# Graph attention network on 1354 nodes, 64 features

A Trainium2 kernel in raw Bass, and a series of changes to it. Each change is traced through the code, then its result is given.

The kernel runs its graph layers over 1354 nodes held as 11 tiles of 128 partitions. The scalar engine turns adjacency rows into bf16, the tensor engine transposes them, and the scalar and vector engines write them to `AT`, which then drives the neighbour sums and the attention masks. In the eight-head layer each head passes over the 11 tiles: the scalar engine starts the scores and takes exponentials, the vector engine picks and applies the leaky slope, and the tensor engine weighs `VST` rows into `ACC`. The per-head values come from `values` matmuls in PSUM banks, which `vall_copy` drains into `VALL`. The engines are ordered by explicit counting semaphores such as `val_mm`, `vall_sb`, `row_mm` and `z_ready`.

## The inputs

The reference program's inputs, by name, type and shape:

~~~text
x: float32 [1354, 64]
adj: int32 [1354, 1354]
L0_gnn_fc_w: float32 [128, 64]
L0_gnn_fc_b: float32 [64]
L0_gnn_attn_w: float32 [64, 1]
L0_gnn_attn_b: float32 [1]
L2_gnn_Qw: float32 [64, 512]
L2_gnn_Qb: float32 [512]
L2_gnn_Kw: float32 [64, 512]
L2_gnn_Kb: float32 [512]
L2_gnn_Vw: float32 [64, 512]
L2_gnn_Vb: float32 [512]
L2_gnn_a: float32 [8, 1024, 8]
L2_gnn_Pw: float32 [512, 64]
L2_gnn_Pb: float32 [64]
L3_gnn_W: float32 [64, 64]
L3_gnn_a: float32 [128, 1]
~~~

## The kernel

This version passes the check below. Parts that the changes do not touch are left out, as marked.

~~~python
from contextlib import ExitStack
import numpy as np
import concourse.bass as bass
from concourse import mybir
from concourse.alu_op_type import AluOpType as ALU
ACT = mybir.ActivationFunctionType
F32 = mybir.dt.float32
BF16 = mybir.dt.bfloat16
I32 = mybir.dt.int32
U16 = mybir.dt.uint16
X_AXIS = mybir.AxisListType.X
P = 128
N, D = 1354, 64
T = -(-N // P)
NP = T * P
LAST = N - (T - 1) * P
H = 8
DH = H * D
EPS = 1e-5
CHUNKS = [(c, min(512, N - c)) for c in range(0, N, 512)]
PADDED = [(c, min(512, NP - c)) for c in range(0, NP, 512)]
HALF = N // 2
GROUPS = [(0, 4), (4, 8), (8, T)]
SKEW = 2
W0 = 3 * D + 1
W2 = D + 1
W3 = D + 3
STAGES = 5
TA = 7
def rows_of(t):
    return LAST if t == T - 1 else P
def graph_kernel(nc, x, adj, fc_w, fc_b, attn_w, attn_b, Qw, Qb, Kw, Kb, Vw, Vb, a, Pw, Pb, W, a3, out, a0_rows):
    with ExitStack() as ctx:
        def sb(name, shape, dt=F32):
            return ctx.enter_context(nc.sbuf_tensor(name, shape, dt))
        def sem(name):
            return ctx.enter_context(nc.semaphore(name))
        AT = sb("AT", [P, T, NP], BF16)
        Z = sb("Z", [P, T, N])
        Zflat = Z[:, :, :].rearrange("p t n -> p (t n)")
        AN_WORDS = T * NP // 2
        AN = Zflat[:, 0:AN_WORDS].bitcast(BF16).rearrange("p (t n) -> p t n", t=T)
        STAGE = Zflat[:, AN_WORDS:AN_WORDS + STAGES * N].bitcast(I32).rearrange("p (s n) -> p s n", s=STAGES)
        X = [sb(f"X{i}", [P, T, D]) for i in range(3)]
        X.append(X[0])
        XS = [sb(f"XS{i}", [P, T, W0], BF16) for i in range(2)]
        RES = sb("RES", [P, T, D])
        Y = sb("Y", [P, T, D])
        CEN = sb("CEN", [P, T, D])
        SQ = sb("SQ", [P, T, D])
        STAT = sb("STAT", [P, 8, T])
        XT = sb("XT", [W2, NP])
        NUMT = sb("NUMT", [W2, NP])
        TERMS = sb("TERMS", [P, N], BF16)
        PICK0 = sb("PICK0", [P, P], BF16)
        LHS1 = sb("LHS1", [P, H, NP], BF16)
        SEL = sb("SEL", [P, 2, H], BF16)
        SELF = sb("SELF", [P, 2, H])
        ROW0 = [sb(f"ROW0_{i}", [P, N]) for i in range(2)]
        VST = [sb(f"VST{i}", [P, T, W2]) for i in range(2)]
        B0 = sb("B0", [P, T, H])
        NEGC = sb("NEGC", [P, H])
        AB = Z[0:4 * H, T - 1, :]
        R1 = Z[0:4 * H, T - 2, :]
        MID = Z[0:4 * H, T - 3, :].bitcast(BF16)[:, 0:N]
        WH = sb("WH", [P, T, W3])
        BACK = WH[:, :, 0:W2]
        IDF = sb("IDF", [P, P])
        IDB = sb("IDB", [P, P], BF16)
        ONES = sb("ONES", [P, P])
        QS, KS = ROW0[0][0:W2, 0:DH], ROW0[0][0:W2, DH:2 * DH]
        VS = ROW0[1][0:W2, 0:DH]
        QKT = ROW0[1][:, DH:DH + 8 * W2].rearrange("p (c d) -> p c d", d=W2)
        VWT = VST[0][0:D, 0:H, :]
        PWS = VST[1][0:D, 0:H, 0:D]
        AW = sb("AW", [P, 8, 2, H])
        W32 = sb("W32", [W2, 4 * H])
        VP = sb("VP", [W2, DH])
        VALL = sb("VALL", [P, T, DH])
        W3S = sb("W3S", [W2, W3])
        A3 = sb("A3", [D, 2])
        WT = sb("WT", [D, D])
        WA3 = sb("WA3", [D, 2])
        FREP = sb("FREP", [D, P])
# ... lines 85 to 87 left out
        NEIGH = sb("NEIGH", [P, D])
        ATW = sb("ATW", [P, D])
        ATB = sb("ATB", [P, 1])
        PBB = sb("PBB", [P, D])
        SC = sb("SC", [P, 3, T])
        WROW = sb("WROW", [P, T])
        MX = sb("MX", [4 * H, 4])
        MXR = sb("MXR", [4 * H, P])
        G2 = sb("G2", [P, 3, 2 * H])
        RDEN = sb("RDEN", [P, T])
        NRM = sb("NRM", [P, T, D])
# ... lines 99 to 105 left out
        PS = ctx.enter_context(nc.psum_tensor("PS", [P, 8, 512], F32))
        PSflat = PS[:, :, :].rearrange("p b n -> p (b n)")
        PSN = PSflat[:, 0:3072].rearrange("p (t n) -> p t n", n=256)
        PSTR = PSflat[:, 3072:4096].bitcast(BF16)
        ACC = PSflat[:, 0:N]
        ZP = PSflat[:, 1536:1536 + N]
        MISC = PSflat[:, 3072:4096]
        def two_banks(bank, width):
            return (PS[:, bank, 0:TA * width].rearrange("p (t n) -> p t n", n=width),
                    PS[:, bank + 1, 0:(T - TA) * width].rearrange("p (t n) -> p t n", n=width),
                    lambda t: PS[:, bank + t // TA, t % TA * width:t % TA * width + width])
        VA, VB, v_block = two_banks(6, W2)
        def vall_bank(t):
            return 1 if t == 0 else 6 + t % 2
        def group_bank(bank, n, width):
            tiles = GROUPS[n][1] - GROUPS[n][0]
            return PS[:, bank + n, 0:tiles * width].rearrange("p (t n) -> p t n", n=width)
        x_in, w_in, wb_in = sem("x_in"), sem("w_in"), sem("wb_in")
        adj_in = [sem(f"adj_in{t}") for t in range(T)]
# ... lines 125 to 151 left out
        def _(sp):
# ... lines 153 to 155 left out
            for t in range(T):
                if t >= STAGES:
                    sp.wait_ge(an_ready, t - STAGES + 1)
                sp.dma_start(STAGE[0:rows_of(t), t % STAGES, :], adj[t * P:t * P + rows_of(t), :]).then_inc(adj_in[t], 16)
            sp.wait_ge(lhs_set, H)
            for n, (c, w) in enumerate(CHUNKS):
                for s, ready in enumerate((hi_ready, mid_ready, lo_ready)):
                    sp.wait_ge(ready, n + 1)
                    sp.dma_start(LHS1[96 + s:97 + s, :, c:c + w], TERMS[32 * s + 3 * H:32 * s + 4 * H, c:c + w]).then_inc(b1_in, 16)
            sp.wait_ge(hi_ready, len(CHUNKS))
            sp.dma_start(a0_rows[:, :], AB[0:H, :]).then_inc(a0_out, 16)
            sp.wait_ge(a0_out, 16)
            for h in range(1, H):
                if h >= 2:
# ... lines 170 to 172 left out
            for n, (lo, hi) in enumerate(GROUPS):
                whole = min(hi, T - 1)
                sp.wait_ge(x_ready, 3 * len(GROUPS) + n + 1)
                sp.dma_start(out[lo * P:whole * P, :].rearrange("(t p) d -> p t d", p=P), Y[:, lo:whole, :]).then_inc(out_done, 16)
            sp.dma_start(out[(T - 1) * P:N, :], Y[0:LAST, T - 1, :]).then_inc(out_done, 16)
            sp.wait_ge(out_done, (len(GROUPS) + 1) * 16)
        @block.gpsimd
        def _(pool):
            count = {}
            def alone(ins, signal):
                count[signal.name] = count.get(signal.name, 0) + 1
                ins.then_inc(signal, 1)
                pool.wait_ge(signal, count[signal.name])
# ... lines 186 to 189 left out
            alone(nc.gpsimd.tensor_copy(IDB[:, :], IDF[:, :]), idents)
            alone(nc.gpsimd.memset(XT[D:W2, :], 1.0), consts)
            alone(nc.gpsimd.memset(XS[0][:, :, W0 - 1:W0], 1.0), consts)
            alone(nc.gpsimd.memset(AN[:, :, N:NP], 0.0), an_pads)
            alone(nc.gpsimd.memset(AN[:, T - 1, 0:N], 1.0), an_pads)
            for k in range(2):
                alone(nc.gpsimd.tensor_tensor(SELF[:, k, :], IDF[:, k * H:(k + 1) * H], IDF[:, 32 + k * H:32 + (k + 1) * H], ALU.add), sel_step)
                alone(nc.gpsimd.tensor_tensor(SEL[:, k, :], SELF[:, k, :], IDF[:, 64 + k * H:64 + (k + 1) * H], ALU.add), sel_step)
            for dst, weight, bias in ((QS, Qw, Qb), (KS, Kw, Kb), (VS, Vw, Vb)):
                pool.dma_start(dst[0:D, :], weight).then_inc(w_in, 16)
                pool.dma_start(dst[D:W2, :], bias.unsqueeze(0)).then_inc(w_in, 16)
            pool.dma_start(PWS[:, :, :], Pw.rearrange("(h d) o -> d h o", d=D)).then_inc(w_in, 16)
            pool.dma_start(A3[:, 0:1], a3[0:D, :]).then_inc(w_in, 16)
# ... lines 203 to 205 left out
            pool.dma_start(PBB[:, :], Pb.partition_broadcast(P)).then_inc(pb_in, 16)
            alone(nc.gpsimd.memset(W3S[:, :], 0.0), w3_zero)
            pool.dma_start(W3S[0:D, 0:D], W).then_inc(w_in, 16)
            alone(nc.gpsimd.memset(W3S[D:W2, D:D + 1], 1.0), consts)
            alone(nc.gpsimd.memset(TERMS[96:P, :], 1.0), terms_set)
            alone(nc.gpsimd.tensor_copy(PICK0[:, :], SEL[:, 0, 0:1].to_broadcast([P, P])), terms_set)
            for n in range(4 * len(GROUPS)):
                if n == len(GROUPS):
                    pool.wait_ge(fold_mm, 1)
                    for values in VST:
                        alone(nc.gpsimd.memset(values[:, :, D:W2], 1.0), val_ones)
                if n == 2 * len(GROUPS):
                    for t in range(T):
                        pool.wait_ge(vall_sb, t + 1)
                        alone(nc.gpsimd.tensor_copy(VST[0][:, t, 0:D], VALL[:, t, 0:D]), v0_set)
                    count[num_added.name] = 1
# ... lines 222 to 230 left out
        def _(act):
            act.dma_start(FC1[0:D, :], fc_w[0:D, :]).then_inc(wb_in, 16)
            act.dma_start(FC1[D:W2, :], fc_b.unsqueeze(0)).then_inc(wb_in, 16)
            act.dma_start(FC2[:, :], fc_w[D:2 * D, :]).then_inc(wb_in, 16)
            act.dma_start(ATW[:, :], attn_w.rearrange("d o -> (d o)").partition_broadcast(P)).then_inc(atw_in, 16)
            act.dma_start(ATB[:, :], attn_b.partition_broadcast(P)).then_inc(atw_in, 16)
            act.wait_ge(x0t_mm, 1)
            nc.scalar.activation(XT[0:D, :], PSflat[0:D, 0:NP], ACT.Copy).then_inc(x0t_sb, 1)
            act.wait_ge(an_pads, 2)
            for t in range(T):
                if t == 4:
                    act.wait_ge(score_dif, 1)
                    nc.scalar.activation(WROW[:, :], SC[:, 2, :], ACT.Exp).then_inc(score_exp, 1)
                act.wait_ge(adj_in[t], 16)
                nc.scalar.activation(AN[0:rows_of(t), t, 0:N], STAGE[0:rows_of(t), t % STAGES, :], ACT.Copy).then_inc(an_ready, 1)
                if t >= T - H:
                    h = t - (T - H)
                    act.wait_ge(sel_step, 4)
                    nc.scalar.activation(LHS1[:, h, :], SEL[:, 1, h:h + 1].to_broadcast([P, NP]), ACT.Copy).then_inc(lhs_set, 1)
                if t >= 1:
                    act.wait_ge(at_mm, t)
                    nc.scalar.activation(AT[:, 8:T, (t - 1) * P:t * P], PSTR[:, 8 * P:T * P].rearrange("p (j i) -> p j i", i=P), ACT.Copy).then_inc(at_hi, 1)
            act.wait_ge(at_mm, T)
            nc.scalar.activation(AT[:, 8:T, (T - 1) * P:NP], PSTR[:, 8 * P:T * P].rearrange("p (j i) -> p j i", i=P), ACT.Copy).then_inc(at_hi, 1)
            act.wait_ge(wts_mm, 1)
            nc.scalar.activation(QKT[:, 0:4, :], PS[:, 6, 0:4 * W2].rearrange("p (c d) -> p c d", d=W2), ACT.Copy)
# ... lines 257 to 262 left out
            nc.scalar.activation(W32[:, :], PS[0:W2, 3, 0:4 * H], ACT.Copy)
            nc.scalar.activation(W3S[0:D, D + 1:D + 2], PS[0:D, 3, 65:66], ACT.Copy)
            nc.scalar.activation(W3S[0:D, D + 2:D + 3], PS[0:D, 3, 64:65], ACT.Copy)
            nc.scalar.activation(WA3[:, :], PS[0:D, 3, 64:66], ACT.Copy)
            nc.scalar.activation(VP[:, :], PS[0:W2, 6, :], ACT.Copy).then_inc(fold_sb, 1)
            def xt_copy(layer, n):
                lo, hi = GROUPS[n]
                act.wait_ge(xt_mm, layer * len(GROUPS) + n + 1)
                nc.scalar.activation(XT[0:D, lo * P:hi * P], PS[0:D, 6 + n % 2, 0:(hi - lo) * P], ACT.Copy).then_inc(xt_sb, 1)
            def vall_copy(lo, hi):
                for t in range(lo, hi):
                    act.wait_ge(val_mm, t + 1)
                    nc.scalar.activation(VALL[:, t, :], PS[:, vall_bank(t), :], ACT.Copy).then_inc(vall_sb, 1)
            def ab_copy(n):
                c, w = CHUNKS[n]
                act.wait_ge(ab_mm, n + 1)
                nc.scalar.activation(AB[:, c:c + w], PS[0:4 * H, 0, 0:w], ACT.Copy)
                nc.scalar.activation(TERMS[0:32, c:c + w], PS[0:4 * H, 0, 0:w], ACT.Copy).then_inc(hi_ready, 1)
            def mid_copy(n):
                c, w = CHUNKS[n]
                act.wait_ge(r1_ready, n + 1)
                nc.scalar.activation(TERMS[32:64, c:c + w], R1[:, c:c + w], ACT.Copy).then_inc(mid_ready, 1)
            def back_copy(h):
                act.wait_ge(num_mm, h + 1)
                act.wait_ge(num_added, h + 1)
                nc.scalar.activation(BACK[:, 0:TA, :], VA, ACT.Copy)
                nc.scalar.activation(BACK[:, TA:T, :], VB, ACT.Copy).then_inc(back_sb, 1)
            def val_copy(h, par):
                nc.scalar.activation(VST[par][:, :, 0:D], VALL[:, :, bass.ds(h * D, D)], ACT.Copy).then_inc(val_sb, 1)
            def z0(h, t, par, reused):
                if t == 0 and reused:
                    act.wait_ge(row_in, 16 * h)
                if reused:
                    act.wait_ge(p_used, (h - 1) * T + t + 1)
                act.sem_inc(waits_done, 1)
                nc.scalar.activation(Z[:, t, :], ROW0[par][:, :], ACT.Identity, bias=B0[:, t, bass.ds(h, 1)]).then_inc(z0_ready, 1)
            def exp(h, t):
                act.wait_ge(leaky_ready, h * T + t + 1)
                act.sem_inc(waits_done, 1)
                nc.scalar.activation(Z[:, t, :], Z[:, t, :], ACT.Exp, bias=NEGC[:, bass.ds(h, 1)]).then_inc(p_ready, 1)
            def sums_copy(h):
                for n, (c, w) in enumerate(CHUNKS):
                    act.wait_ge(acc_mm, 3 * h + n + 1)
                    nc.scalar.activation(NUMT[:, c:c + w], ACC[0:W2, c:c + w], ACT.Copy).then_inc(acc_sb, 1)
            def head(h, par, first, last):
                for t in range(T):
                    if t < T - 1:
                        z0(h, t + 1, par, not first)
                    elif not last:
                        z0(h + 1, 0, 1 - par, True)
                    if t == 3 and not first:
                        sums_copy(h - 1)
                    if t >= 2:
                        exp(h, t - 2)
                    elif not first:
                        exp(h - 1, T - 2 + t)
                    if t == 1 and not first:
                        val_copy(h, par)
                    if first and t < T - 2:
                        vall_copy(t + 2, t + 3)
                    if first:
                        if t == 0:
                            act.wait_ge(guards, 1)
                    if t == 5 and not first:
                        back_copy(h - 1)
            xt_copy(0, 0)
            ab_copy(0)
            xt_copy(0, 1)
            ab_copy(1)
            mid_copy(0)
            vall_copy(0, 1)
            xt_copy(0, 2)
            ab_copy(2)
            mid_copy(1)
            mid_copy(2)
            for half, src in enumerate((MISC, PSflat[:, 512:])):
                act.wait_ge(row_mm, half + 1)
                nc.scalar.activation(ROW0[0][:, half * HALF:(half + 1) * HALF], src[:, 0:HALF], ACT.Copy).then_inc(row_sb, 1)
            act.wait_ge(row_sb, 2)
            act.wait_ge(a0_out, 16)
            act.wait_ge(b0_sb, 1)
            z0(0, 0, 0, False)
            vall_copy(1, 2)
            act.wait_ge(val_ones, len(VST))
            head(0, 0, True, False)
            with act.Fori(0, H // 2 - 1) as pair:
                head(2 * pair + 1, 1, False, False)
                head(2 * pair + 2, 0, False, False)
# ... lines 351 to 354 left out
            def wh_copy(n):
                lo, hi = GROUPS[n]
                act.wait_ge(wh_mm, n + 1)
                nc.scalar.activation(WH[:, lo:hi, :], group_bank(3, n, W3), ACT.Copy).then_inc(wh_sb, 1)
            xt_copy(1, 0)
            xt_copy(1, 1)
# ... lines 361 to 367 left out
            for n, (c, w) in enumerate(CHUNKS):
                act.wait_ge(f_mm, n + 1)
                nc.scalar.activation(R3[:, c:c + w], ACC[:, c:c + w], ACT.Exp, bias=C3[:, 1:2], scale=0.8).then_inc(r3_exp, 1)
            for n, (c, w) in enumerate(CHUNKS):
                lo, hi = GROUPS[n]
                act.wait_ge(acc3_mm, n + 1)
                nc.scalar.activation(NUMT[:, c:c + w], ZP[0:W2, c:c + w], ACT.Copy).then_inc(acc3_sb, 1)
                act.wait_ge(elu_in, n + 1)
                nc.scalar.activation(SQ[:, lo:hi, :], CEN[:, lo:hi, :], ACT.Exp).then_inc(elu_exp, 1)
        @block.vector
        def _(dve):
            done = [0]
            chain = sem("dve_chain")
            def link(ins):
                done[0] += 1
                ins.then_inc(chain, 1)
                dve.wait_ge(chain, done[0])
            def wide(ap, n):
                return ap.unsqueeze(2).to_broadcast([P, n, D])
            def thirds(src, dst, lo, hi):
                link(nc.vector.tensor_copy(dst[:, lo:hi, 0:D], src[:, lo:hi, :]))
                link(nc.vector.tensor_tensor(RES[:, lo:hi, :], src[:, lo:hi, :], dst[:, lo:hi, 0:D], ALU.subtract))
                link(nc.vector.tensor_copy(dst[:, lo:hi, D:2 * D], RES[:, lo:hi, :]))
                return nc.vector.tensor_tensor(dst[:, lo:hi, 2 * D:3 * D], RES[:, lo:hi, :], dst[:, lo:hi, D:2 * D], ALU.subtract)
            def tick(ins):
                done[0] += 1
                ins.then_inc(chain, 1)
                return done[0]
            norms = [0]
            def row_sum(src, stat, lo, hi):
                return nc.vector.tensor_reduce(STAT[:, stat, lo:hi], src[:, lo:hi, :], X_AXIS, ALU.add)
            def centre(src, lo, hi):
                return nc.vector.scalar_tensor_tensor(CEN[:, lo:hi, :], wide(STAT[:, 0, lo:hi], hi - lo), -1.0 / D, src[:, lo:hi, :], ALU.mult, ALU.add)
            def square(lo, hi):
                return nc.vector.tensor_tensor(SQ[:, lo:hi, :], CEN[:, lo:hi, :], CEN[:, lo:hi, :], ALU.mult)
            def variance(lo, hi):
                return nc.vector.tensor_scalar(STAT[:, 2, lo:hi], STAT[:, 4, lo:hi], 1.0 / D, EPS, ALU.mult, ALU.add)
            def var_of(src, lo, hi):
                link(row_sum(src, 0, lo, hi))
                link(centre(src, lo, hi))
                link(square(lo, hi))
                link(row_sum(SQ, 4, lo, hi))
                variance(lo, hi).then_inc(var_ready, 1)
            def scaled(dst, lo, hi):
                norms[0] += 1
                dve.wait_ge(rstd_ready, norms[0])
                return nc.vector.tensor_tensor(dst[:, lo:hi, :], CEN[:, lo:hi, :], wide(STAT[:, 3, lo:hi], hi - lo), ALU.mult)
            def sum_thirds(dst, lo, hi):
                link(nc.vector.tensor_reduce(dst[:, lo:hi, :], PSN[:, lo:hi, 0:3 * D].rearrange("p t (s d) -> p t d s", s=3), X_AXIS, ALU.add))
# ... lines 417 to 421 left out
            thirds(X[0], XS[0], 0, T).then_inc(xs_ready, 1)
            dve.wait_ge(x0t_sb, 1)
            nc.vector.tensor_scalar(X1R[:, :], ONES[0:D, :], XT[0:D, 1:2], None, ALU.mult).then_inc(x1_rows, 1)
            dve.wait_ge(hid_mm, 1)
            link(nc.vector.tensor_copy(NEIGH[:, :], PS[:, 5, 0:D]))
            nc.vector.tensor_tensor(CEN[:, :, :], PSflat[:, 3 * 512:3 * 512 + T * D].rearrange("p (t d) -> p t d", d=D), NEIGH[:, :].unsqueeze(1).to_broadcast([P, T, D]), ALU.add).then_inc(hid_read, 1)
            dve.wait_ge(hid_read, 1)
            def scores_begun():
                link(nc.vector.scalar_tensor_tensor(SQ[:, :, :], CEN[:, :, :], 0.01, CEN[:, :, :], ALU.mult, ALU.max))
                dve.wait_ge(atw_in, 32)
                link(nc.vector.tensor_tensor(CEN[:, :, :], SQ[:, :, :], ATW[:, :].unsqueeze(1).to_broadcast([P, T, D]), ALU.mult))
            def scores_ended():
                link(nc.vector.tensor_reduce(SC[:, 1, :], CEN[:, :, :], X_AXIS, ALU.add))
                link(nc.vector.tensor_scalar(SC[:, 0, :], SC[:, 1, :], ATB[:, 0:1], None, ALU.add))
                link(nc.vector.tensor_tensor(SC[:, 1, :], SC[:, 0, :], SC[:, 0, :], ALU.max))
                nc.vector.tensor_tensor(SC[:, 2, :], SC[:, 0, :], SC[:, 1, :], ALU.subtract).then_inc(score_dif, 1)
            def sums0(lo, hi):
                n = hi - lo
                dve.wait_ge(sum0_mm, hi)
                sum_thirds(NRM, lo, hi)
                link(nc.vector.tensor_tensor(RDEN[:, lo:hi], PSN[:, lo:hi, W0 - 1], WROW[:, lo:hi], ALU.mult))
                link(nc.vector.reciprocal(STAT[:, 5, lo:hi], RDEN[:, lo:hi]))
                link(nc.vector.tensor_tensor(STAT[:, 6, lo:hi], STAT[:, 5, lo:hi], WROW[:, lo:hi], ALU.mult))
                link(nc.vector.tensor_tensor(NRM[:, lo:hi, :], NRM[:, lo:hi, :], wide(STAT[:, 6, lo:hi], n), ALU.mult))
                link(nc.vector.tensor_tensor(Y[:, lo:hi, :], NRM[:, lo:hi, :], X[0][:, lo:hi, :], ALU.add))
            def input1(lo, hi):
                link(scaled(X[1], lo, hi))
                thirds(X[1], XS[1], lo, hi).then_inc(x_ready, 1)
            for t in range(T):
                dve.wait_ge(at_mm, t + 1)
                nc.vector.tensor_copy(AT[:, 0:8, t * P:(t + 1) * P], PSTR[:, 0:8 * P].rearrange("p (j i) -> p j i", i=P)).then_inc(at_lo, 1)
                if t == 0:
                    scores_begun()
                if t == 1:
                    scores_ended()
                for g in GROUPS[:-1]:
# ... lines 458 to 468 left out
            def sums1(lo, hi):
                dve.wait_ge(sum1_mm, hi)
                sum_thirds(NRM, lo, hi)
                link(nc.vector.scalar_tensor_tensor(Y[:, lo:hi, :], X[1][:, lo:hi, :], 2.0, NRM[:, lo:hi, :], ALU.mult, ALU.add))
            def ab_thirds(n):
                c, w = CHUNKS[n]
                dve.wait_ge(hi_ready, n + 1)
                nc.vector.tensor_tensor(R1[:, c:c + w], AB[:, c:c + w], TERMS[0:32, c:c + w], ALU.subtract).then_inc(r1_ready, 1)
                dve.wait_ge(r1_ready, n + 1)
                link(nc.vector.tensor_copy(MID[:, c:c + w], R1[:, c:c + w]))
                nc.vector.tensor_tensor(TERMS[64:96, c:c + w], R1[:, c:c + w], MID[:, c:c + w], ALU.subtract).then_inc(lo_ready, 1)
                link(nc.vector.tensor_reduce(MX[:, n:n + 1], AB[:, c:c + w], X_AXIS, ALU.max))
            for n, g in enumerate(GROUPS):
                sums1(*g)
                var_of(Y, *g)
                if n == 2:
                    ab_thirds(0)
                scaled(X[2], *g).then_inc(x_ready, 1)
            for n in range(1, len(CHUNKS)):
                ab_thirds(n)
            dve.wait_ge(at_hi, T)
            link(nc.vector.tensor_reduce(MX[:, 3:4], MX[:, 0:3], X_AXIS, ALU.max))
            nc.vector.tensor_scalar(MXR[:, :], ONES[0:4 * H, :], MX[:, 3:4], None, ALU.mult).then_inc(mxr_ready, 1)
            dve.wait_ge(b0_mm, 1)
            dve.wait_ge(pb_in, 16)
            nc.vector.tensor_copy(B0[:, :, :], PS[:, 3, 0:T * H].rearrange("p (t h) -> p t h", h=H)).then_inc(b0_sb, 1)
            nc.vector.tensor_tensor(Y[:, :, :], X[2][:, :, :], PBB[:, :].unsqueeze(1).to_broadcast([P, T, D]), ALU.add).then_inc(num_added, 1)
            dve.wait_ge(max_mm, 1)
            link(nc.vector.tensor_copy(G2[:, 0, :], PS[:, 0, 0:2 * H]))
            link(nc.vector.tensor_tensor(G2[:, 1, :], PS[:, 0, 2 * H:4 * H], G2[:, 0, :], ALU.add))
# ... lines 499 to 501 left out
            dve.wait_ge(fold_sb, 1)
            nc.vector.tensor_scalar(FREP[:, :], ONES[0:D, :], WA3[:, 0:1], None, ALU.mult).then_inc(f_rows, 1)
            def pick(h, t):
                dve.wait_ge(z0_ready, h * T + t + 1)
                dve.wait_ge(z1_mm, h * T + t + 1)
                dve.sem_inc(tiles_picked, 1)
                nc.vector.copy_predicated(Z[:, t, :], AT[:, t, 0:N].bitcast(U16), ZP).then_inc(z_ready, 1)
            def leaky(h, t):
                dve.wait_ge(z_ready, h * T + t + 1)
                nc.vector.scalar_tensor_tensor(Z[:, t, :], Z[:, t, :], 0.2, Z[:, t, :], ALU.mult, ALU.max).then_inc(leaky_ready, 1)
            def inverted(h):
                dve.wait_ge(back_sb, h + 1)
                dve.wait_ge(num_added, h + 1)
                nc.vector.reciprocal(RDEN[:, :], BACK[:, :, D]).then_inc(rden_ready, 1)
            def head(h, first):
                for t in range(T):
                    pick(h, t)
                    if t > 0:
                        leaky(h, t - 1)
                    elif not first:
                        leaky(h - 1, T - 1)
                    if t == 7 and not first:
                        inverted(h - 1)
# ... lines 525 to 557 left out
            for k in range(11 + SKEW * (len(GROUPS) - 1)):
                for n in range(len(GROUPS)):
                    if 0 <= k - SKEW * n < 11:
                        output_step(k - SKEW * n, n)
            dve.wait_ge(wh_sb, len(GROUPS))
            nc.vector.tensor_reduce(MX3[:, 0:2], WH[:, 0:T - 1, D + 1:D + 3].rearrange("p t n -> p n t"), X_AXIS, ALU.max)
            link(nc.vector.tensor_reduce(MX3[:, 2:3], WH[:, 0:T - 1, D + 1], X_AXIS, ALU.min))
            nc.vector.tensor_tensor(MX3[0:LAST, 0:2], MX3[0:LAST, 0:2], WH[0:LAST, T - 1, D + 1:D + 3], ALU.max)
            link(nc.vector.tensor_tensor(MX3[0:LAST, 2:3], MX3[0:LAST, 2:3], WH[0:LAST, T - 1, D + 1:D + 2], ALU.min))
            nc.vector.scalar_tensor_tensor(MX3[:, 1:2], MX3[:, 2:3], -1.0, MX3[:, 1:2], ALU.mult, ALU.max).then_inc(max3_ready, 1)
            dve.wait_ge(max3_mm, 1)
            link(nc.vector.tensor_reduce(MX3T[:, P:P + 1], PS[0:2, 6, 0:P], X_AXIS, ALU.max))
# ... lines 570 to 574 left out
            for n, (c, w) in enumerate(CHUNKS):
                dve.wait_ge(r3_exp, n + 1)
                for t in range(T):
                    nc.vector.scalar_tensor_tensor(Z[:, t, c:c + w], R3[:, c:c + w], S3[:, t:t + 1], AT[:, t, c:c + w], ALU.max, ALU.mult).then_inc(p3_ready, 1)
            for n, (lo, hi) in enumerate(GROUPS):
                sums = group_bank(0, n, W2)
                dve.wait_ge(num3_mm, n + 1)
                link(nc.vector.reciprocal(RDEN[:, lo:hi], sums[:, :, D]))
                link(nc.vector.tensor_tensor(NRM[:, lo:hi, :], sums[:, :, 0:D], wide(RDEN[:, lo:hi], hi - lo), ALU.mult))
                nc.vector.tensor_scalar(CEN[:, lo:hi, :], NRM[:, lo:hi, :], 0.0, None, ALU.min).then_inc(elu_in, 1)
                link(nc.vector.scalar_tensor_tensor(RES[:, lo:hi, :], NRM[:, lo:hi, :], 0.0, X[3][:, lo:hi, :], ALU.max, ALU.add))
                dve.wait_ge(elu_exp, n + 1)
# ... lines 587 to 590 left out
        def _(pe):
# ... lines 592 to 597 left out
            pe.wait_ge(x0t_sb, 1)
            pe.wait_ge(wb_in, 3 * 16)
            pe.wait_ge(consts, 1)
            for t in range(T):
                mm(PSflat[:, 3 * 512 + t * D:3 * 512 + (t + 1) * D], XT[:, t * P:(t + 1) * P], FC1[:, :], start=True, stop=True)
            pe.wait_ge(x1_rows, 1)
            mm(PS[:, 5, 0:D], X1R[:, :], FC2[:, :], start=True, stop=True).then_inc(hid_mm, 1)
            def adj_transposed(it):
                pe.wait_ge(an_ready, it + 1)
                for j in range(T):
                    ins = tr(PSTR[:, j * P:(j + 1) * P], AN[:, bass.ds(it, 1), j * P:(j + 1) * P].rearrange("p a j -> p (a j)"), IDB[:, :])
                ins.then_inc(at_mm, 1)
            def sums(it, width, signal):
                xs = XS[0] if width == W0 else XS[1]
                for j in range(T):
                    ins = mm(PSN[:, bass.ds(it, 1), 0:width].rearrange("p a n -> p (a n)"),
                             AT[:, j, bass.ds(it * P, P)], xs[:, j, 0:width], start=j == 0, stop=j == T - 1)
                ins.then_inc(signal, 1)
            pe.wait_ge(xs_ready, 1)
            pe.wait_ge(consts, 2)
            adj_transposed(0)
            with pe.Fori(0, T // 2) as pair:
                for it in (2 * pair + 1, 2 * pair + 2):
                    pe.wait_ge(at_lo, it)
                    pe.wait_ge(at_hi, it)
                    adj_transposed(it)
                    pe.wait_ge(hid_read, 1)
                    sums(it - 1, W0, sum0_mm)
            pe.wait_ge(at_lo, T)
# ... lines 627 to 633 left out
            for h in range(H):
                tr(PS[0:D, h // 4, h % 4 * W2:(h % 4 + 1) * W2], VS[:, h * D:(h + 1) * D], IDF[0:W2, 0:W2])
            tr(PS[0:D, 2, 0:D], W3S[0:D, 0:D], IDF[0:D, 0:D]).then_inc(wts_mm, 1)
            pe.wait_ge(wts_sb, 1)
            for half in range(2):
# ... lines 639 to 645 left out
            pe.wait_ge(fold_sb, 1)
            pe.wait_ge(x_ready, len(GROUPS))
            with pe.Fori(0, 2) as group:
                for u in range(4):
                    sums(4 * group + u, 3 * D, sum1_mm)
            def x_transposed(layer, src, n):
                lo, hi = GROUPS[n]
                pe.wait_ge(x_ready, len(GROUPS) * (layer + 1) + n + 1)
                if n == 2:
                    pe.wait_ge(xt_sb, len(GROUPS) * layer + 1)
                for t in range(lo, hi):
                    ins = tr(PS[0:D, 6 + n % 2, (t - lo) * P:(t - lo + 1) * P], src[:, t, :], IDF[:, :])
                ins.then_inc(xt_mm, 1)
            def ab(n):
                c, w = CHUNKS[n]
                pe.wait_ge(xt_sb, n + 1)
                if n > 0:
                    pe.wait_ge(hi_ready, n)
                mm(PS[0:4 * H, 0, 0:w], W32[:, :], XT[:, c:c + w], start=True, stop=True).then_inc(ab_mm, 1)
            def b0(lo, hi):
                for t in range(lo, hi):
                    ins = mm(PS[:, 3, t * H:(t + 1) * H], XT[:, t * P:(t + 1) * P], W32[:, 2 * H:3 * H], start=True, stop=True)
                return ins
            def values(lo, hi):
                for t in range(lo, hi):
                    if t >= 3:
                        pe.wait_ge(vall_sb, t - 1)
                    mm(PS[:, vall_bank(t), :], XT[:, t * P:(t + 1) * P], VP[:, :], start=True, stop=True).then_inc(val_mm, 1)
            def row_of_first(half):
                dst = MISC if half == 0 else PSflat[:, 512:]
                for c in range(0, HALF, 512):
                    w = min(512, HALF - c)
                    ins = mm(dst[:, c:c + w], PICK0[:, :], TERMS[:, half * HALF + c:half * HALF + c + w], start=True, stop=True)
                ins.then_inc(row_mm, 1)
            sums(8, 3 * D, sum1_mm)
            x_transposed(0, X[2], 0)
            sums(9, 3 * D, sum1_mm)
            ab(0)
            sums(10, 3 * D, sum1_mm)
            x_transposed(0, X[2], 1)
            ab(1)
            b0(0, 8)
            values(0, 1)
            x_transposed(0, X[2], 2)
            ab(2)
            b0(8, T).then_inc(b0_mm, 1)
            pe.wait_ge(mid_ready, 2)
            pe.wait_ge(lo_ready, 2)
            row_of_first(0)
            def z1(h, t):
                for c, w in CHUNKS:
                    ins = mm(ZP[:, c:c + w], LHS1[:, bass.ds(h, 1), t * P:(t + 1) * P].rearrange("p a n -> p (a n)"),
                             TERMS[:, c:c + w], start=True, stop=True)
                ins.then_inc(z1_mm, 1)
            def weigh(h, t, par, first):
                k = rows_of(t)
                if first:
                    pe.wait_ge(v0_set, t + 1)
                elif t == 0:
                    pe.wait_ge(val_sb, h)
                pe.wait_ge(p_ready, h * T + t + 1)
                for n, (c, w) in enumerate(CHUNKS):
                    if t == 0 and not first:
                        pe.wait_ge(acc_sb, 3 * (h - 1) + n + 1)
                    ins = mm(ACC[0:W2, c:c + w], VST[par][0:k, t, :], Z[0:k, t, c:c + w], start=t == 0, stop=t == T - 1)
                    if t == T - 1:
                        ins.then_inc(acc_mm, 1)
                    if n == len(CHUNKS) - 1 and t < T - 1:
                        ins.then_inc(p_used, 1)
                if t == T - 1:
                    pe.sem_inc(p_used, 1)
            def sums_back(h):
                pe.wait_ge(acc_sb, 3 * h + 3)
                for t in range(T):
                    ins = tr(v_block(t), NUMT[:, t * P:(t + 1) * P], IDF[0:W2, 0:W2])
                ins.then_inc(num_mm, 1)
            def head(h, par, first, last):
                for t in range(T):
                    pe.wait_ge(z_ready, h * T + t + 1)
                    if t < T - 1:
                        z1(h, t + 1)
                    elif not last:
                        z1(h + 1, 0)
                    if last and t >= 7:
                        if t == 7:
                            weigh(h, 4, par, first)
                        weigh(h, t - 2, par, first)
                    elif t >= 3:
                        weigh(h, t - 3, par, first)
                    elif not first:
                        weigh(h - 1, T - 3 + t, 1 - par, False)
                    if first and t < T - 2:
                        values(t + 2, t + 3)
                    if t == 4 and not first:
                        sums_back(h - 1)
            pe.wait_ge(mid_ready, len(CHUNKS))
            pe.wait_ge(lo_ready, len(CHUNKS))
            pe.wait_ge(vall_sb, 1)
            row_of_first(1)
            pe.wait_ge(row_sb, 1)
            pe.wait_ge(mxr_ready, 1)
            mm(PS[:, 0, 0:4 * H], MXR[:, :], IDF[0:4 * H, 0:4 * H], start=True, stop=True).then_inc(max_mm, 1)
            pe.wait_ge(b0_sb, 1)
            pe.wait_ge(b1_in, 3 * len(CHUNKS) * 16)
            z1(0, 0)
            values(1, 2)
            pe.wait_ge(row_sb, 2)
            head(0, 0, True, False)
            pe.wait_ge(v0_set, T)
            with pe.Fori(0, H // 2 - 1) as pair:
                head(2 * pair + 1, 1, False, False)
                head(2 * pair + 2, 0, False, False)
            head(H - 1, 1, False, True)
            weigh(H - 1, T - 2, 1, False)
            weigh(H - 1, T - 1, 1, False)
            for n, (lo, hi) in enumerate(GROUPS):
                pe.wait_ge(acc_sb, 3 * (H - 1) + n + 1)
                for t in range(lo, hi):
                    ins = tr(PS[:, 3 + n, (t - lo) * W2:(t - lo + 1) * W2], NUMT[:, t * P:(t + 1) * P], IDF[0:W2, 0:W2])
                ins.then_inc(last_mm, 1)
            def features3(n):
                lo, hi = GROUPS[n]
                pe.wait_ge(xt_sb, len(GROUPS) + n + 1)
                for t in range(lo, hi):
                    ins = mm(PS[:, 3 + n, (t - lo) * W3:(t - lo + 1) * W3], XT[:, t * P:(t + 1) * P], W3S[:, :], start=True, stop=True)
                ins.then_inc(wh_mm, 1)
            def f_row(n):
                c, w = CHUNKS[n]
                mm(ACC[:, c:c + w], FREP[:, :], XT[0:D, c:c + w], start=True, stop=True).then_inc(f_mm, 1)
            def weigh3(n, lo, hi):
                c, w = CHUNKS[n]
                for t in range(lo, hi):
                    k = rows_of(t)
                    pe.wait_ge(p3_ready, n * T + t + 1)
                    ins = mm(ZP[0:W2, c:c + w], WH[0:k, t, 0:W2], Z[0:k, t, c:c + w], start=t == 0, stop=t == T - 1)
                if hi == T:
                    ins.then_inc(acc3_mm, 1)
# ... lines 783 to 785 left out
            x_transposed(1, X[3], 2)
            features3(1)
            features3(2)
            pe.wait_ge(f_rows, 1)
            f_row(0)
            pe.wait_ge(wh_sb, len(GROUPS))
            pe.wait_ge(max3_ready, 1)
            tr(PS[0:2, 6, 0:P], MX3[:, 0:2], IDF[:, :]).then_inc(max3_mm, 1)
            pe.wait_ge(max3_ready, 2)
            mm(PS[:, 6, 0:2], MX3T[:, 0:P], IDF[0:2, 0:2], start=True, stop=True).then_inc(max3_mm, 1)
            f_row(1)
            f_row(2)
            def group3_back(n):
                lo, hi = GROUPS[n]
                pe.wait_ge(acc3_sb, n + 1)
                pe.wait_ge(r3_exp, len(CHUNKS))
                for t in range(lo, hi):
                    ins = tr(PS[:, n, (t - lo) * W2:(t - lo + 1) * W2], NUMT[:, t * P:(t + 1) * P], IDF[0:W2, 0:W2])
                ins.then_inc(num3_mm, 1)
# ... lines 805 to 812 left out
_INS = ['x', 'adj', 'L0_gnn_fc_w', 'L0_gnn_fc_b', 'L0_gnn_attn_w', 'L0_gnn_attn_b', 'L2_gnn_Qw', 'L2_gnn_Qb',
        'L2_gnn_Kw', 'L2_gnn_Kb', 'L2_gnn_Vw', 'L2_gnn_Vb', 'L2_gnn_a', 'L2_gnn_Pw', 'L2_gnn_Pb', 'L3_gnn_W', 'L3_gnn_a']
def kernel(**inputs):
# ... lines 816 to 819 left out
    for name in _INS:
        arr = np.ascontiguousarray(inputs[name])
        arrays[f"in_{name}_dram"] = arr
        args.append(nc.dram_tensor(f"in_{name}_dram", arr.shape, mybir.dt.from_np(arr.dtype), kind="ExternalInput").ap())
    args.append(nc.dram_tensor("out_dram", (N, D), F32, kind="ExternalOutput").ap())
    args.append(nc.dram_tensor("a0_rows_dram", (H, N), F32, kind="Internal").ap())
# ... lines 826 to 829 left out
~~~

## The check

Each version is built for the chip and then run in the instruction-level simulator with its race detector on. The run must end, and the outputs must be finite and agree with the reference within bounds. A version can fail by a data race (a PSUM bank conflict among them), a semaphore race, a deadlock, NaN or inf, wrong values, a read of memory that it has not written, or a refusal by the build. The simulator fills memory that was never written with NaN and refuses most reads of bytes that still belong to an earlier tile.

## Change 1, to the kernel above

~~~diff
--- before.py
+++ after.py
@@ -745,10 +745,10 @@
             pe.wait_ge(row_sb, 1)
             pe.wait_ge(mxr_ready, 1)
             mm(PS[:, 0, 0:4 * H], MXR[:, :], IDF[0:4 * H, 0:4 * H], start=True, stop=True).then_inc(max_mm, 1)
+            values(2, 3)
             pe.wait_ge(b0_sb, 1)
             pe.wait_ge(b1_in, 3 * len(CHUNKS) * 16)
             z1(0, 0)
-            values(1, 2)
             pe.wait_ge(row_sb, 2)
             head(0, 0, True, False)
             pe.wait_ge(v0_set, T)
@@ -756,8 +756,8 @@
                 head(2 * pair + 1, 1, False, False)
                 head(2 * pair + 2, 0, False, False)
             head(H - 1, 1, False, True)
-            weigh(H - 1, T - 2, 1, False)
-            weigh(H - 1, T - 1, 1, False)
+            for t in range(T - 3, T):
+                weigh(H - 1, t, 1, False)
             for n, (lo, hi) in enumerate(GROUPS):
                 pe.wait_ge(acc_sb, 3 * (H - 1) + n + 1)
                 for t in range(lo, hi):
~~~

The tensor engine's `values(1, 2)` after `z1(0, 0)` gives way to `values(2, 3)` after the `max_mm` matmul, and the closing `weigh` calls become a loop from `T - 3`. Two things are to be checked: whether bank 7 holds tile 1's values when `vall_copy(1, 2)` reads it, and whether each tile of head `H - 1` enters `ACC` exactly once.

`vall_bank(1)` is 7 and `vall_bank(2)` is 6. `values(0, 1)` brings `val_mm` to 1, and `values(2, 3)` fills bank 6 and brings it to 2. `vall_copy(1, 2)` waits for exactly 2, then reads all 128 partitions and 512 columns of bank 7. Earlier, in the printed lines, `adj_transposed` reached the first 192 words of that bank, `x_transposed` with `n` = 1 wrote partitions 0 to 63, and `row_of_first(0)` wrote 165 columns. Partitions 64 to 127 of columns 192 to 511 lie outside all three. The head's `values` calls begin at tile 2, and its next bank 7 write, tile 3, waits for `vall_sb` 2, which this very copy supplies. The count therefore opens the copy for a tile that was not computed, and it reads unwritten PSUM.

In the last head, `t` = 7 weighs tiles 4 and 5, and `t` = 8, 9, 10 weigh 6, 7, 8. The loop from `T - 3` adds tile 8 to `ACC` again. That second fault belongs to head 7; the unwritten read comes before head 0.

Verdict: it reads memory that it has not written, or goes out of bounds.

Result: the version read memory that it had not written, or went out of bounds.

~~~text
RuntimeError: Attempt to read data for psum tensor PS (id: 1) accessed memory that's partially uninitialized
~~~

## Change 2, to the kernel above

~~~diff
--- before.py
+++ after.py
@@ -342,7 +342,6 @@
             act.wait_ge(a0_out, 16)
             act.wait_ge(b0_sb, 1)
             z0(0, 0, 0, False)
-            vall_copy(1, 2)
             act.wait_ge(val_ones, len(VST))
             head(0, 0, True, False)
             with act.Fori(0, H // 2 - 1) as pair:
@@ -734,13 +733,13 @@
                         weigh(h, t - 3, par, first)
                     elif not first:
                         weigh(h - 1, T - 3 + t, 1 - par, False)
-                    if first and t < T - 2:
-                        values(t + 2, t + 3)
+                    if first and t < T - 3:
+                        values(t + 3, t + 4)
                     if t == 4 and not first:
                         sums_back(h - 1)
             pe.wait_ge(mid_ready, len(CHUNKS))
             pe.wait_ge(lo_ready, len(CHUNKS))
-            pe.wait_ge(vall_sb, 1)
+            pe.wait_ge(vall_sb, 2)
             row_of_first(1)
             pe.wait_ge(row_sb, 1)
             pe.wait_ge(mxr_ready, 1)
~~~

The change removes `vall_copy(1, 2)`, shifts the `values` calls in the tensor engine's first head one tile later, and raises the `vall_sb` wait before `row_of_first(1)` to 2. Two things are to be checked: whether `vall_sb` can reach 2 before `row_of_first(1)` has run, and whether tiles 1 and 2 of `VALL` each get both their `values` matmul and their `vall_copy`.

On the scalar engine `vall_copy(0, 1)` brings `vall_sb` to 1. After it come `xt_copy(0, 2)`, `ab_copy(2)`, `mid_copy(1)`, `mid_copy(2)` and the two row copies, each behind `act.wait_ge(row_mm, half + 1)`. The next `vall_copy` is tile 2 inside `head(0, 0, True, False)`, behind both row copies.

`row_of_first(0)` raises `row_mm` to 1, which frees the first row copy. The second needs `row_mm` 2, and that increment belongs to `row_of_first(1)`. The tensor engine stands in front of `row_of_first(1)` at `pe.wait_ge(vall_sb, 2)`. So it waits at 1 of 2 for a copy that the scalar engine makes only after `row_mm` 2, while the scalar engine waits at 1 of 2 for the matmuls behind that wait. Neither count can move.

Tile 1 still has `values(1, 2)` but has lost its copy. Tile 2 has its copy at `t` = 0 but no matmul, since the head now computes tiles 3 to 10. Both faults lie behind the stalled wait and are never reached.

Verdict: it deadlocks.

Result: the version deadlocked.

~~~text
DeadlockException: Deadlock detected!
simulate(): machine quiescent with 17 timeline(s) still parked — deadlock:
  Core 0: PE waits for ACT, ACT waits for PE.
  The program has branches, so an instruction said to be still to come may never run.
  Core 0: PE is stuck at I-2452 
~~~

## Change 3, to the kernel above

~~~diff
--- before.py
+++ after.py
@@ -769,9 +769,8 @@
                 for t in range(lo, hi):
                     ins = mm(PS[:, 3 + n, (t - lo) * W3:(t - lo + 1) * W3], XT[:, t * P:(t + 1) * P], W3S[:, :], start=True, stop=True)
                 ins.then_inc(wh_mm, 1)
-            def f_row(n):
-                c, w = CHUNKS[n]
-                mm(ACC[:, c:c + w], FREP[:, :], XT[0:D, c:c + w], start=True, stop=True).then_inc(f_mm, 1)
+            def f_row(lo, hi):
+                return mm(ACC[:, lo:hi], FREP[:, :], XT[0:D, lo:hi], start=True, stop=True)
             def weigh3(n, lo, hi):
                 c, w = CHUNKS[n]
                 for t in range(lo, hi):
@@ -786,15 +785,16 @@
             x_transposed(1, X[3], 2)
             features3(1)
             features3(2)
-            pe.wait_ge(f_rows, 1)
-            f_row(0)
             pe.wait_ge(wh_sb, len(GROUPS))
             pe.wait_ge(max3_ready, 1)
             tr(PS[0:2, 6, 0:P], MX3[:, 0:2], IDF[:, :]).then_inc(max3_mm, 1)
+            pe.wait_ge(f_rows, 1)
+            f_row(0, 256)
             pe.wait_ge(max3_ready, 2)
             mm(PS[:, 6, 0:2], MX3T[:, 0:P], IDF[0:2, 0:2], start=True, stop=True).then_inc(max3_mm, 1)
-            f_row(1)
-            f_row(2)
+            f_row(256, 512).then_inc(f_mm, 1)
+            for c, w in CHUNKS[1:]:
+                f_row(c, c + w).then_inc(f_mm, 1)
             def group3_back(n):
                 lo, hi = GROUPS[n]
                 pe.wait_ge(acc3_sb, n + 1)
~~~

The first `f_row` chunk is split into two 256-column matmuls placed around the wait for the second `max3_ready`, with `f_mm` signalled by the second piece. Two things are to be checked: whether columns 0 to 255 of `ACC` keep their data through the `start=True` matmul on columns 256 to 511, and whether the first `f_mm` count implies that both pieces have been written.

`ACC` begins at column 0 of `PSflat`, so `f_row(0, 256)` and `f_row(256, 512)` write the two halves of bank 0. Its old contents are out: `pe.wait_ge(acc_sb, 3 * (H - 1) + n + 1)` has already required 24 copies. By the PSUM page of the Trainium skill, a matmul that opens a group clears the written-bits of its bank and leaves the other columns' data readable. Cleared bits matter only to a later accumulating matmul, and every `f_row` both starts and stops. The matmul between the pieces goes to `PS[:, 6, 0:2]`, in bank 6. Columns 0 to 255 keep their data.

The first piece carries no increment; the second raises `f_mm` to 1. The skill's TensorE page states that matmuls complete in program order, so count 1 covers both pieces. `CHUNKS[1:]` adds two more, and the scalar engine's waits for 1, 2 and 3 are all met.

`pe.wait_ge(f_rows, 1)` still precedes the first piece, and the vector engine raises `f_rows` straight after `dve.wait_ge(fold_sb, 1)`, so its later position closes no circle.

Verdict: it passes the check.

Result: the version passed the check.

## Change 4, to the kernel above

~~~diff
--- before.py
+++ after.py
@@ -26,7 +26,12 @@
 W2 = D + 1
 W3 = D + 3
 STAGES = 5
+EARLY = 2
 TA = 7
+def late_values(t):
+    def reached(step):
+        return min(T, EARLY + 2 * min(step, 3) + max(step - 3, 0))
+    return reached(t), reached(t + 1)
 def rows_of(t):
     return LAST if t == T - 1 else P
 def graph_kernel(nc, x, adj, fc_w, fc_b, attn_w, attn_b, Qw, Qb, Kw, Kb, Vw, Vb, a, Pw, Pb, W, a3, out, a0_rows):
@@ -116,7 +121,7 @@
                     lambda t: PS[:, bank + t // TA, t % TA * width:t % TA * width + width])
         VA, VB, v_block = two_banks(6, W2)
         def vall_bank(t):
-            return 1 if t == 0 else 6 + t % 2
+            return 1 + t if t < EARLY else 6 + t % 2
         def group_bank(bank, n, width):
             tiles = GROUPS[n][1] - GROUPS[n][0]
             return PS[:, bank + n, 0:tiles * width].rearrange("p (t n) -> p t n", n=width)
@@ -192,9 +197,6 @@
             alone(nc.gpsimd.memset(XS[0][:, :, W0 - 1:W0], 1.0), consts)
             alone(nc.gpsimd.memset(AN[:, :, N:NP], 0.0), an_pads)
             alone(nc.gpsimd.memset(AN[:, T - 1, 0:N], 1.0), an_pads)
-            for k in range(2):
-                alone(nc.gpsimd.tensor_tensor(SELF[:, k, :], IDF[:, k * H:(k + 1) * H], IDF[:, 32 + k * H:32 + (k + 1) * H], ALU.add), sel_step)
-                alone(nc.gpsimd.tensor_tensor(SEL[:, k, :], SELF[:, k, :], IDF[:, 64 + k * H:64 + (k + 1) * H], ALU.add), sel_step)
             for dst, weight, bias in ((QS, Qw, Qb), (KS, Kw, Kb), (VS, Vw, Vb)):
                 pool.dma_start(dst[0:D, :], weight).then_inc(w_in, 16)
                 pool.dma_start(dst[D:W2, :], bias.unsqueeze(0)).then_inc(w_in, 16)
@@ -208,6 +210,9 @@
             pool.dma_start(W3S[0:D, 0:D], W).then_inc(w_in, 16)
             alone(nc.gpsimd.memset(W3S[D:W2, D:D + 1], 1.0), consts)
             alone(nc.gpsimd.memset(TERMS[96:P, :], 1.0), terms_set)
+            for k in range(2):
+                alone(nc.gpsimd.tensor_tensor(SELF[:, k, :], IDF[:, k * H:(k + 1) * H], IDF[:, 32 + k * H:32 + (k + 1) * H], ALU.add), sel_step)
+                alone(nc.gpsimd.tensor_tensor(SEL[:, k, :], SELF[:, k, :], IDF[:, 64 + k * H:64 + (k + 1) * H], ALU.add), sel_step)
             alone(nc.gpsimd.tensor_copy(PICK0[:, :], SEL[:, 0, 0:1].to_broadcast([P, P])), terms_set)
             for n in range(4 * len(GROUPS)):
                 if n == len(GROUPS):
@@ -318,9 +323,8 @@
                         exp(h - 1, T - 2 + t)
                     if t == 1 and not first:
                         val_copy(h, par)
-                    if first and t < T - 2:
-                        vall_copy(t + 2, t + 3)
                     if first:
+                        vall_copy(*late_values(t))
                         if t == 0:
                             act.wait_ge(guards, 1)
                     if t == 5 and not first:
@@ -334,6 +338,7 @@
             xt_copy(0, 2)
             ab_copy(2)
             mid_copy(1)
+            vall_copy(1, EARLY)
             mid_copy(2)
             for half, src in enumerate((MISC, PSflat[:, 512:])):
                 act.wait_ge(row_mm, half + 1)
@@ -342,7 +347,6 @@
             act.wait_ge(a0_out, 16)
             act.wait_ge(b0_sb, 1)
             z0(0, 0, 0, False)
-            vall_copy(1, 2)
             act.wait_ge(val_ones, len(VST))
             head(0, 0, True, False)
             with act.Fori(0, H // 2 - 1) as pair:
@@ -474,10 +478,10 @@
                 c, w = CHUNKS[n]
                 dve.wait_ge(hi_ready, n + 1)
                 nc.vector.tensor_tensor(R1[:, c:c + w], AB[:, c:c + w], TERMS[0:32, c:c + w], ALU.subtract).then_inc(r1_ready, 1)
+                nc.vector.tensor_reduce(MX[:, n:n + 1], AB[:, c:c + w], X_AXIS, ALU.max)
                 dve.wait_ge(r1_ready, n + 1)
                 link(nc.vector.tensor_copy(MID[:, c:c + w], R1[:, c:c + w]))
                 nc.vector.tensor_tensor(TERMS[64:96, c:c + w], R1[:, c:c + w], MID[:, c:c + w], ALU.subtract).then_inc(lo_ready, 1)
-                link(nc.vector.tensor_reduce(MX[:, n:n + 1], AB[:, c:c + w], X_AXIS, ALU.max))
             for n, g in enumerate(GROUPS):
                 sums1(*g)
                 var_of(Y, *g)
@@ -487,6 +491,7 @@
             for n in range(1, len(CHUNKS)):
                 ab_thirds(n)
             dve.wait_ge(at_hi, T)
+            dve.wait_ge(lo_ready, len(CHUNKS))
             link(nc.vector.tensor_reduce(MX[:, 3:4], MX[:, 0:3], X_AXIS, ALU.max))
             nc.vector.tensor_scalar(MXR[:, :], ONES[0:4 * H, :], MX[:, 3:4], None, ALU.mult).then_inc(mxr_ready, 1)
             dve.wait_ge(b0_mm, 1)
@@ -668,7 +673,7 @@
                 return ins
             def values(lo, hi):
                 for t in range(lo, hi):
-                    if t >= 3:
+                    if t >= EARLY + 2:
                         pe.wait_ge(vall_sb, t - 1)
                     mm(PS[:, vall_bank(t), :], XT[:, t * P:(t + 1) * P], VP[:, :], start=True, stop=True).then_inc(val_mm, 1)
             def row_of_first(half):
@@ -689,9 +694,9 @@
             x_transposed(0, X[2], 2)
             ab(2)
             b0(8, T).then_inc(b0_mm, 1)
-            pe.wait_ge(mid_ready, 2)
-            pe.wait_ge(lo_ready, 2)
-            row_of_first(0)
+            values(1, EARLY)
+            pe.wait_ge(mxr_ready, 1)
+            mm(PS[:, 0, 0:4 * H], MXR[:, :], IDF[0:4 * H, 0:4 * H], start=True, stop=True).then_inc(max_mm, 1)
             def z1(h, t):
                 for c, w in CHUNKS:
                     ins = mm(ZP[:, c:c + w], LHS1[:, bass.ds(h, 1), t * P:(t + 1) * P].rearrange("p a n -> p (a n)"),
@@ -734,21 +739,18 @@
                         weigh(h, t - 3, par, first)
                     elif not first:
                         weigh(h - 1, T - 3 + t, 1 - par, False)
-                    if first and t < T - 2:
-                        values(t + 2, t + 3)
+                    if first:
+                        values(*late_values(t))
                     if t == 4 and not first:
                         sums_back(h - 1)
             pe.wait_ge(mid_ready, len(CHUNKS))
             pe.wait_ge(lo_ready, len(CHUNKS))
-            pe.wait_ge(vall_sb, 1)
+            row_of_first(0)
+            pe.wait_ge(vall_sb, EARLY)
             row_of_first(1)
-            pe.wait_ge(row_sb, 1)
-            pe.wait_ge(mxr_ready, 1)
-            mm(PS[:, 0, 0:4 * H], MXR[:, :], IDF[0:4 * H, 0:4 * H], start=True, stop=True).then_inc(max_mm, 1)
             pe.wait_ge(b0_sb, 1)
             pe.wait_ge(b1_in, 3 * len(CHUNKS) * 16)
             z1(0, 0)
-            values(1, 2)
             pe.wait_ge(row_sb, 2)
             head(0, 0, True, False)
             pe.wait_ge(v0_set, T)
~~~

The change gives value tile 1 its own early bank, reschedules later value tiles with `late_values`, and moves the `SEL` build, the `MX` reductions and the `max_mm` matmul. Two things are to be checked: whether each bank named by `vall_bank` is free when `values` writes it and drained before its next writer, and whether all three `MX` columns are complete before their final reduction.

`vall_bank` gives tile 0 bank 1, tile 1 bank 2, and later tiles banks 6 and 7 in turn. `values(1, EARLY)` follows `ab(2)`, whose wait for `xt_sb` 3 lies behind the last `sums1` read of `PSN`, so bank 2 is free. `row_of_first(1)` reuses banks 1 and 2 behind `pe.wait_ge(vall_sb, EARLY)`; both copies precede `mid_copy(2)` and need no `row_mm`. Tiles 2 and 3 come after `pe.wait_ge(row_sb, 2)`, when `MISC` is drained. `late_values` yields 2–3, 4–5, 6–7, 8, 9, 10 on both engines. Tile `t` from 4 on waits for `t - 1` copies, which include tile `t - 2`, its bank's previous holder.

Each `MX` column is reduced after `hi_ready` for its chunk. Behind it come the `MID` copy, waited out by `link`, and the `TERMS[64:96, c:c + w]` subtract that raises `lo_ready`. `dve.wait_ge(lo_ready, len(CHUNKS))` holds the final reduction until the third. Each `MX` reduction stands before the subtract that raises `lo_ready`, on the same engine, whose queue the skill's PSUM page calls strict FIFO, so the waited third count covers all three reductions. `mxr_ready` follows `hi_ready` 3, so the `max_mm` matmul finds bank 0 drained.

Verdict: it passes the check.

Result: the version passed the check.

## Change 5, on top of change 4

~~~diff
--- before.py
+++ after.py
@@ -210,9 +210,6 @@
             pool.dma_start(W3S[0:D, 0:D], W).then_inc(w_in, 16)
             alone(nc.gpsimd.memset(W3S[D:W2, D:D + 1], 1.0), consts)
             alone(nc.gpsimd.memset(TERMS[96:P, :], 1.0), terms_set)
-            for k in range(2):
-                alone(nc.gpsimd.tensor_tensor(SELF[:, k, :], IDF[:, k * H:(k + 1) * H], IDF[:, 32 + k * H:32 + (k + 1) * H], ALU.add), sel_step)
-                alone(nc.gpsimd.tensor_tensor(SEL[:, k, :], SELF[:, k, :], IDF[:, 64 + k * H:64 + (k + 1) * H], ALU.add), sel_step)
             alone(nc.gpsimd.tensor_copy(PICK0[:, :], SEL[:, 0, 0:1].to_broadcast([P, P])), terms_set)
             for n in range(4 * len(GROUPS)):
                 if n == len(GROUPS):
@@ -248,10 +245,6 @@
                     nc.scalar.activation(WROW[:, :], SC[:, 2, :], ACT.Exp).then_inc(score_exp, 1)
                 act.wait_ge(adj_in[t], 16)
                 nc.scalar.activation(AN[0:rows_of(t), t, 0:N], STAGE[0:rows_of(t), t % STAGES, :], ACT.Copy).then_inc(an_ready, 1)
-                if t >= T - H:
-                    h = t - (T - H)
-                    act.wait_ge(sel_step, 4)
-                    nc.scalar.activation(LHS1[:, h, :], SEL[:, 1, h:h + 1].to_broadcast([P, NP]), ACT.Copy).then_inc(lhs_set, 1)
                 if t >= 1:
                     act.wait_ge(at_mm, t)
                     nc.scalar.activation(AT[:, 8:T, (t - 1) * P:t * P], PSTR[:, 8 * P:T * P].rearrange("p (j i) -> p j i", i=P), ACT.Copy).then_inc(at_hi, 1)
@@ -270,6 +263,9 @@
             nc.scalar.activation(W3S[0:D, D + 2:D + 3], PS[0:D, 3, 64:65], ACT.Copy)
             nc.scalar.activation(WA3[:, :], PS[0:D, 3, 64:66], ACT.Copy)
             nc.scalar.activation(VP[:, :], PS[0:W2, 6, :], ACT.Copy).then_inc(fold_sb, 1)
+            act.wait_ge(sel_step, 4)
+            for h in range(H):
+                nc.scalar.activation(LHS1[:, h, :], SEL[:, 1, h:h + 1].to_broadcast([P, NP]), ACT.Copy).then_inc(lhs_set, 1)
             def xt_copy(layer, n):
                 lo, hi = GROUPS[n]
                 act.wait_ge(xt_mm, layer * len(GROUPS) + n + 1)
~~~

The change deletes the GpSimd loop that stood before the `PICK0` copy and moves the scalar engine's eight `LHS1` copies from the adjacency loop to after `fold_sb`. Two things are to be checked: whether `sel_step` reaches the 4 that the scalar engine waits for, and whether `SEL` has been written when the `PICK0` copy reads it.

In the version it starts from, the GpSimd loop over `k` in `range(2)` runs two `alone` additions per pass, each with `sel_step`: four increments. The diff deletes that loop and adds no increment elsewhere. The scalar engine now meets `act.wait_ge(sel_step, 4)` after the `fold_sb` copies, with the count at 0, so it would park there before the first `LHS1` copy.

The same deleted lines wrote `SELF[:, k, :]` and, from it, `SEL[:, k, :]`. On the GpSimd queue the `TERMS[96:P, :]` memset is now followed directly by `alone(nc.gpsimd.tensor_copy(PICK0[:, :], SEL[:, 0, 0:1].to_broadcast([P, P])), terms_set)`. That memset waits only for its own increment of `terms_set`, so the copy is issued next and reads column 0 of a `SEL` that has never been filled.

The parked `sel_step` wait is a second fault. A deadlock shows only when every engine has stopped, and the `PICK0` copy does not depend on the scalar engine's wait, so the unwritten read is met first.

Verdict: it reads memory that it has not written, or goes out of bounds.

Result: the version read memory that it had not written, or went out of bounds.

~~~text
RuntimeError: Attempt to read data for sbuf tensor SEL (id: 23) accessed memory that's uninitialized
~~~
